# A change to a kernel

A Trainium2 kernel in raw Bass for eight cores. Each change is traced through the code before it is run; then its result is given, and at the end why.

## The inputs

The reference program's inputs, by name, type and shape, before any split over the cores:

~~~text
L0_attn_x: float32 [16, 256, 128]
L0_attn_in_proj_w: float32 [512, 128]
L0_attn_conv_w: float32 [256, 1, 4]
L0_attn_conv_b: float32 [256]
L0_attn_x_proj_w: float32 [40, 256]
L0_attn_dt_proj_w: float32 [256, 8]
L0_attn_dt_proj_b: float32 [256]
L0_attn_A_log: float32 [256, 16]
L0_attn_D: float32 [256]
L0_attn_out_proj_w: float32 [128, 256]
L0_attn_ln1_g: float32 [128]
L0_attn_ln1_b: float32 [128]
L0_attn_ln2_g: float32 [128]
L0_attn_ln2_b: float32 [128]
L0_attn_ffn_w1: float32 [512, 128]
L0_attn_ffn_b1: float32 [512]
L0_attn_ffn_w2: float32 [128, 512]
L0_attn_ffn_b2: float32 [128]
L0_ffn_Wg: float32 [8, 128, 512]
L0_ffn_Wu: float32 [8, 128, 512]
L0_ffn_Wd: float32 [8, 512, 128]
~~~

## The kernel

This version passes the check below. Parts that the changes do not touch are left out, as marked.

~~~python
from contextlib import ExitStack
import concourse.bass as bass
from concourse import mybir
F32 = mybir.dt.float32
F32R = mybir.dt.float32r
ALU = mybir.AluOpType
ACT = mybir.ActivationFunctionType
CORES = 8
P = 128
EPS = 1e-5
DMA = 16
TAPS = 4
NS = 16
# ... lines 14 to 24 stand in the diff
DVE_AT = {"scan 0": -4.22, "read 0": -4.11, "scan 1": -3.11, "read 1": -2.11, "scan 2": -1.12, "scan 3": -0.7,
          "scan 4": -0.65, "read 2": -0.16, "read 3": 0.53, "read 4": 0.59, "scan 5": 1.19, "add_quad 0": 1.64,
          "scan 6": 1.74, "read 5": 1.74, "scan 7": 1.84, "read 6": 2.64, "scan 8": 2.74, "read 7": 2.95,
          "scan 9": 3.44, "scan 10": 3.63, "read 8": 3.64, "add_quad 1": 3.64, "read 9": 4.24, "read 10": 4.44,
          "scan 11": 4.84, "scan 12": 5.43, "read 11": 6.42, "scan 13": 6.52, "scan 14": 6.63, "read 12": 6.67,
          "add_quad 2": 6.73, "scan 15": 7.04, "read 13": 7.05, "read 14": 7.14, "read 15": 8.99,
          "add_quad 3": 8.991, "gate": 9.64, "norm2": 10.03, "norm2_end": 11.311, "norm3": 13.56,
          "norm3_end": 13.561, "split_x": 14.42, "norm4": 18.92, "norm4_end": 19.67}
ACT_AT = {"split_hi 5": 2.5, "split_hi 6": 3, "split_down 0": 8.36, "split_down 1": 9, "split_hi 7": 9.39,
# ... lines 34 to 41 stand in the diff
           "split_down 7": 15.99}
def placed(table, start, end):
    for key in sorted((k for k, at in table.items() if start <= at < end), key=table.get):
        name, *numbers = key.split()
        yield name, [int(n) for n in numbers]
def build(nc, x, packed, conv_rows, win, xproj, rank_w, wout, w1, w2, ffn_b2, wg, wu, wd, bc_dram, out):
    NCH, L, DM = x.shape
    NE, _, FF = wg.shape
    NJ = L // P
    DI = win.shape[1] // 2
    NT = DI // P
    WIDE = NT * L
    FT = FF // P
    PAIRS = NE * FT // 2
    FFT = w1.shape[1] // P
    BC = 2 * NS
# ... lines 58 to 64 stand in the diff
    SPLITS = range(PAIRS - 2, NCH * PAIRS - 2)
    assert DM == P and NT == 2 and NCH == 2 and NJ == 2 and WIDE == 512
    with ExitStack() as ctx:
        def sb(name, shape, dt=F32):
            return ctx.enter_context(nc.sbuf_tensor(name, shape, dt))
        def bank(name):
            return ctx.enter_context(nc.psum_tensor(name, [P, 512], F32))
        def sem(name):
            return ctx.enter_context(nc.semaphore(name))
        par = sb("par", [P, PACKED])
        a_neg = sb("a_neg", [P, NT, NS])
        win_sb = sb("win_sb", [P, 2 * DI])
        wconv = sb("wconv", [P, TAPS, DI])
        xproj_sb = sb("xproj_sb", [P, NT, XP])
        wdt = sb("wdt", [P, NT, DI])
        bc_raw = sb("bc_raw", [BC, L])
# ... lines 81 to 88 left out
        ident = sb("ident", [P, P])
        ident_r = sb("ident_r", [P, P], F32R)
        diag_d = sb("diag_d", [P, NT, P])
        idle = sb("idle", [P, 256], mybir.dt.bfloat16)
# ... lines 93 to 99 stand in the diff
        xnT = sb("xnT", [P, NCH, TAPS - 1 + L])
        xc = sb("xc", [P, NCH, WIDE])
        sz = sb("sz", [P, NCH, WIDE])
        bc = sb("bc", [XP, NCH, L], F32R)
# ... lines 104 to 122 stand in the diff
        hT = sb("hT", [P, L])
        fh = wconv
        x_hi = sb("x_hi", [P, NCH, L], F32R)
        x_lo = sb("x_lo", [P, NCH, L], F32R)
        sg = sb("sg", [P, 2, 2 * L])
# ... lines 128 to 135 left out
        ps_u = [bank("ps_u0"), bank("ps_u1")]
        ps_m = bank("ps_m")
        ps_b = bank("ps_b")
# ... lines 139 to 156 stand in the diff
        w_hi_made, w_lo_made = [sem(f"w_hi_made{e}") for e in range(NE)], sem("w_lo_made")
        wd_hi_made, wd_lo_made = sem("wd_hi_made"), sem("wd_lo_made")
        ln_steps = [sem(f"ln_steps{k}") for k in range(4)]
        ln_var = [sem(f"ln_var{k}") for k in range(4)]
        ln_rstd = [sem(f"ln_rstd{k}") for k in range(4)]
        ln_done = [sem(f"ln_done{k}") for k in range(4)]
        turned = [sem(f"turned{k}") for k in range(4)]
# ... lines 164 to 172 stand in the diff
        y2_ready, out_done, x1_ready, xs_ready, hT_ready, xs1_ready = (
            sem("y2_ready"), sem("out_done"), sem("x1_ready"), sem("xs_ready"), sem("hT_ready"), sem("xs1_ready"))
        ffn1_done, fh_ready, ffn2_done, x2_ready = sem("ffn1_done"), sem("fh_ready"), sem("ffn2_done"), sem("x2_ready")
        x_hi_ready, x_lo_ready = sem("x_hi_ready"), sem("x_lo_ready")
        gates_full, ups_full, silu_ready, hm_ready, hm_hi_ready, hm_lo_ready, down_done = (
            sem("gates_full"), sem("ups_full"), sem("silu_ready"), sem("hm_ready"), sem("hm_hi_ready"),
            sem("hm_lo_ready"), sem("down_done"))
        yT_ready, res_ready = sem("yT_ready"), sem("res_ready")
        def col(name, k=0):
            return par[:, PACK[name][0] + k:PACK[name][0] + k + 1]
        def tile(t):
            return slice(t * L, (t + 1) * L)
        def blk(j):
# ... lines 186 to 193 stand in the diff
        def twice(a):
            return a.unsqueeze(1).to_broadcast([P, NT, L])
        def both(a):
            return a.rearrange("p (t l) -> p t l", t=NT)
        block = ctx.enter_context(nc.Block())
        @block.sync
        def _(sp):
            def load_expert(e):
                if e >= STAGE_RING:
                    sp.wait_ge(w_hi_made[e - STAGE_RING], 1)
                since(sp, w_lo_made, e - STAGE_RING + 1)
                slot = w_stage[:, e % STAGE_RING, :, :]
                done = stage_loaded[e % STAGE_RING]
                sp.dma_start(slot[:, 0, :], wg[e, :, :]).then_inc(done, DMA)
                sp.dma_start(slot[:, 1, :], wu[e, :, :]).then_inc(done, DMA)
            def load_down(e):
# ... lines 210 to 216 stand in the diff
                g = c * NQ + q
                since(sp, w_ready, 2 * (g - B_RING) + 1)
# ... lines 219 to 229 stand in the diff
            def load_x(c):
                sp.dma_start(xf[:, c, :, :], x[c, :, :].rearrange("(j p) d -> p j d", p=P)).then_inc(x_loaded[c], DMA)
            load_x(0)
# ... lines 233 to 238 stand in the diff
            store_bc(0)
            for q in range(2, B_RING):
                load_b(0, q)
            sp.dma_start(wout_sb[:, :, :], wout.rearrange("(t p) n -> p t n", p=P)).then_inc(tailw_loaded, DMA)
            sp.dma_start(w1_sb[:, :], w1).then_inc(tailw_loaded, DMA)
            sp.dma_start(w2_sb[:, :, :], w2.rearrange("(k p) n -> p k n", p=P)).then_inc(tailw_loaded, DMA)
            for q in range(B_RING, NQ):
                load_b(0, q)
            load_expert(3)
            for e in range(4):
                load_down(e)
            load_expert(4)
# ... lines 251 to 263 stand in the diff
            for c in range(NCH):
                store(c)
            sp.wait_ge(stored, DMA * NCH)
        @block.tensor
        def _(pe):
            mm = nc.tensor.matmul
            def turn(k, c, dst, src):
                for j in range(NJ):
                    last = nc.tensor.transpose(dst[:, blk(j)], src[:, blk(j)], ident[:, :])
                last.then_inc(turned[k], 1)
            def wake(times, dst):
                pe.wait_ge(zeroed, 1)
                for _ in range(times):
                    mm(dst[:, 0:256], idle[:, 0:P], idle[:, :], start=True, stop=True)
            def turn1(c):
# ... lines 279 to 298 stand in the diff
                if c == 0:
# ... lines 300 to 306 stand in the diff
                last.then_inc(z_done, 1)
            def x_proj(c):
                pe.wait_ge(xc_ready, NT * (c + 1))
# ... lines 310 to 312 left out
                for t in range(NT):
                    last = mm(ps_m[0:XP, 0:L], xproj_sb[:, t, :], xc[:, c, tile(t)], start=(t == 0), stop=(t == NT - 1))
                last.then_inc(xproj_done, 1)
            def fold_dt():
                pe.wait_ge(rank_loaded, DMA)
# ... lines 318 to 329 stand in the diff
                    pe.wait_ge(wdt_ready, 1)
                for t, dst in enumerate((ps_y, ps_c)):
                    last = mm(dst[:, 0:L], wdt[:, k, blk(t)], xc[:, 0, tile(k)], start=(k == 0), stop=(k == NT - 1))
                    if k == NT - 1:
                        last.then_inc(dt_done, 1)
            def dt_second():
                pe.wait_ge(xc_ready, 2 * NT)
                for k in range(NT):
                    for t in range(NT):
                        last = mm(ps_m[:, tile(t)], wdt[:, k, blk(t)], xc[:, 1, tile(k)], start=(k == 0 and t == 0),
                                  stop=(k == NT - 1 and t == NT - 1))
                last.then_inc(dt_done, NT)
            def spread(dst, c, n0, s):
                for i in range(2):
                    last = mm(dst[:, tile(i)], pick_r[:, n0 + i:n0 + i + 1].to_broadcast([XP, P]), bc[:, c, :],
                              start=True, stop=True)
                last.then_inc(s, 1)
# ... lines 347 to 362 stand in the diff
                    pe.wait_ge(diag_made, NT)
                    for t in range(NT):
# ... lines 365 to 376 stand in the diff
            def out_proj(c, dst):
                if c == 0:
                    pe.wait_ge(scanned, NS)
# ... lines 380 to 382 left out
                for j in range(NJ):
                    for t in range(NT):
                        last = mm(dst[:, blk(j)], y2[:, t * L + j * P:t * L + (j + 1) * P], wout_sb[:, t, :],
# ... lines 386 to 394 left out
            def ffn2(c, f, dst):
                pe.wait_ge(fh_ready, FFT * c + f + 1)
                for j in range(NJ):
                    last = mm(dst[:, blk(j)], fh[:, f, blk(j)], w2_sb[:, f, :], start=(c == 1 and f == 0 and j == 0),
# ... lines 399 to 401 left out
            def up(c, p):
# ... lines 403 to 408 left out
                for part, dst, s in ((0, ps_g[p % 2], gates_full), (1, ps_u[p % 2], ups_full)):
                    for i in range(2):
# ... lines 411 to 415 left out
                        last = mm(dst[:, tile(i)], w_hi[:, e, part, f], x_lo[:, c, :], start=False, stop=True)
                    last.then_inc(s, 1)
            def down(c, p):
# ... lines 419 to 434 left out
                for i in range(2):
                    f, t, stop = blk(2 * half + i), tile(i), g in (PAIRS - 1, SPLITS.stop - 1) and i == 1
                    if split:
                        mm(acc, wd_hi[:, e, f], hm_hi[:, p % 2, t], start=False, stop=False)
                        mm(acc, wd_hi[:, e, f], hm_lo[:, p % 2, t], start=False, stop=False)
                        last = mm(acc, wd_lo[:, e, f], hm_hi[:, p % 2, t], start=False, stop=stop)
                    else:
                        last = mm(acc, w_down[:, e, f], hm[:, p % 2, t], start=False, stop=stop)
                last.then_inc(down_done, 1)
            def down_turned(p, dst):
# ... lines 445 to 449 left out
                for i in range(2):
                    for j in range(NJ):
                        last = mm(dst[:, blk(j)], hm[:, p % 2, i * L + j * P:i * L + (j + 1) * P],
                                  w_down[:, e, blk(2 * half + i)], start=(p == PAIRS - 2 and i == 0 and j == 0),
                                  stop=(p == PAIRS - 1 and i == 1 and j == NJ - 1))
                last.then_inc(down_done, 1)
            def add_turned(dst):
                pe.wait_ge(yT_ready, NCH)
                for j in range(NJ):
                    mm(dst[:, blk(j)], yT[:, blk(j)], ident[:, :], start=False, stop=False)
# ... lines 460 to 497 stand in the diff
            turn23(1, 0, ps_u[0])
            pe.wait_ge(xs_ready, 1)
            add_in(xs[:, 0, :].rearrange("p (j d) -> p j d", d=DM), ps_g[0])
            wake(3, ps_m)
# ... lines 502 to 507 left out
            wake(20, ps_m)
            turn23(2, 0, ps_g[1])
            wake(7, ps_m)
            def beside(start, end):
# ... lines 512 to 517 stand in the diff
                        turn23(1, 1, ps_c)
                    if name == "ffn1":
                        ffn1(1, i, (ps_y, ps_b)[i % 2])
# ... lines 521 to 536 left out
        def _(act):
            fn = nc.scalar.activation
            def evac1(c):
                act.wait_ge(turned[0], c + 1)
# ... lines 541 to 548 stand in the diff
                fn(sz[:, c, :], ps_m[:, :], ACT.Copy).then_inc(z_copied, 1)
            def silu_z(c):
                act.wait_ge(z_copied, c + 1)
                fn(sz[:, c, :], sz[:, c, :], ACT.Silu).then_inc(sz_ready, 1)
            def softplus(c):
                nc.scalar.preload_act_table_set("softplus")
                for t in range(NT):
                    act.wait_ge(dt_done, t + 1 if c == 0 else 2 * NT)
                    src = (ps_y, ps_c)[t][:, 0:L] if c == 0 else ps_m[:, tile(t)]
                    fn(dt[:, c, tile(t)], src, ACT.Softplus, bias=col("dt_b", t)).then_inc(dt_ready, 1)
                nc.scalar.preload_act_table_set("exp_and_others")
            def exps(c, n):
# ... lines 561 to 566 stand in the diff
                if c == 0:
                    since(act, scanned, n - DA0_RING + 1)
                elif n >= DA_RING:
                    act.wait_ge(scanned, NS + n - DA_RING + 1)
                for t in range(NT):
                    dst = ps_dA[n % DA0_RING][:, t * L + 1:(t + 1) * L] if c == 0 else dA[:, n % DA_RING, t, 1:L]
                    last = fn(dst, dt[:, c, t * L + 1:(t + 1) * L], ACT.Exp, scale=a_neg[:, t, n:n + 1])
                last.then_inc(dA_ready, 1)
            def copy_b(q):
                if q == 0:
                    act.wait_ge(w_first, 1)
                    fn(b_rep[:, 0, L:2 * L], ps_b[:, L:2 * L], ACT.Copy).then_inc(b_copied, 1)
# ... lines 579 to 584 stand in the diff
            def diag(t):
                act.wait_ge(ident_made, 1)
                fn(diag_d[:, t, :], ident[:, :], ACT.Copy, scale=col("D", t)).then_inc(diag_made, 1)
            def evac2(c, src):
                act.wait_ge(turned[1], c + 1)
                fn(hT[:, :], src[:, 0:L], ACT.Identity, scale=col("g2"), bias=col("b2")).then_inc(hT_ready, 1)
# ... lines 591 to 600 left out
            def split_down(k):
# ... lines 602 to 604 left out
                fn(wd_hi[:, e, :], w_down[:, e, :], ACT.Copy).then_inc(wd_hi_made, 1)
            def silu(c, p):
                g = c * PAIRS + p
                act.wait_ge(gates_full, g + 1)
                since(act, hm_ready, g - 1)
# ... lines 610 to 615 stand in the diff
                fn(hm_hi[:, g % 2, :], hm[:, g % 2, :], ACT.Copy).then_inc(hm_hi_ready, 1)
            def take_sum(c):
# ... lines 618 to 624 stand in the diff
            nc.scalar.preload_act_table_set("exp_and_others")
            act.wait_ge(par_loaded, DMA)
            lo, hi = PACK["A_log"]
            fn(a_neg[:, :, :].rearrange("p t n -> p (t n)"), par[:, lo:hi], ACT.Exp).then_inc(a_exp, 1)
# ... lines 629 to 636 left out
            for n in range(NS):
# ... lines 638 to 644 left out
                if n == 8:
                    nc.scalar.preload_act_table_set("silu_and_others")
                    for t in range(NT):
# ... lines 648 to 654 stand in the diff
                split_hi(e)
            for n in range(NS):
# ... lines 657 to 679 left out
        def _(dve):
            tt, ts, stt = nc.vector.tensor_tensor, nc.vector.tensor_scalar, nc.vector.scalar_tensor_tensor
            def ln_stats(k, c, src):
                for j in range(NJ):
                    last = nc.vector.bn_stats(stats[:, k, c, j, :], src[:, blk(j)])
                last.then_inc(ln_steps[k], 1)
                dve.wait_ge(ln_steps[k], 2 * c + 1)
                for j in range(NJ):
                    last = nc.vector.bn_aggr(mv[:, k, c, j, :], stats[:, k, c, j, :])
# ... lines 689 to 691 left out
            def ln_norm(k, c, dst, src):
                dve.wait_ge(ln_rstd[k], c + 1)
                for j in range(NJ):
                    last = ts(dst[:, j, :], src[:, blk(j)], mv[:, k, c, j, 0:1], rstd[:, k, c, j:j + 1],
# ... lines 696 to 702 left out
            def evac1(c):
                dve.wait_ge(turned[0], c + 1)
                dve.wait_ge(par_loaded, DMA)
# ... lines 706 to 765 stand in the diff
            def add_quad(r):
# ... lines 767 to 777 stand in the diff
                dve.wait_ge(z_done, NCH)
                since(dve, out_done, c)
                if c:
                    for t in range(NT):
                        stt(y2[:, tile(t)], xc[:, c, tile(t)], col("D", t), ps_y[:, tile(t)], ALU.mult, ALU.add).then_inc(dx_added, 1)
# ... lines 783 to 832 left out
            def hm_low(g):
# ... lines 834 to 836 left out
                tt(hm_lo[:, g % 2, :], hm[:, g % 2, :], hm_hi[:, g % 2, :].bitcast(F32), ALU.subtract).then_inc(hm_lo_ready, 1)
            def norm4(c, src):
                if c == 0:
                    dve.wait_ge(turned[3], 1)
                else:
                    dve.wait_ge(down_done, NCH * PAIRS)
# ... lines 843 to 869 stand in the diff
                        scan(1, *numbers)
                    if name == "read":
                        read(1, *numbers)
# ... lines 873 to 915 left out
            norm4_end(1, ps_b)
        @block.gpsimd
        def _(pool):
            tt = nc.gpsimd.tensor_tensor
# ... lines 920 to 943 stand in the diff
                    pool.wait_ge(x_loaded[c], DMA)
                    tt(xb[:, c, :, :], xf[:, c, :, :], b2_rows[:, :].unsqueeze(1).to_broadcast([P, NJ, DM]),
                       ALU.add).then_inc(xb_ready, 1)
            def residuals():
                pool.wait_ge(xb_ready, NCH)
                pool.wait_ge(x1_ready, 1)
                tt(xs[:, 1, :], x1[:, :], xb[:, 1, :, :].rearrange("p j d -> p (j d)"), ALU.add).then_inc(xs1_ready, 1)
            def split_lo(e):
                pool.wait_ge(w_hi_made[e], 1)
                tt(w_lo[:, e, :, :], w_stage[:, e % STAGE_RING, :, :], w_hi[:, e, :, :].bitcast(F32),
                   ALU.subtract).then_inc(w_lo_made, 1)
# ... lines 955 to 960 stand in the diff
            nc.gpsimd.memset(pick[:, :], 0.0).then_inc(pick_steps, 1)
            pool.wait_ge(consts_made, 1)
            pool.wait_ge(pick_steps, 2)
            nc.gpsimd.affine_select(out=ident[:, :], in_=ident[:, :], compare_op=ALU.not_equal, fill=1.0,
                                    base=0, pattern=[[-1, P]], channel_multiplier=1).then_inc(ident_made, 1)
            rsqrt(0, 0)
            for part in range(2):
                nc.gpsimd.affine_select(out=pick[:, :], in_=pick[:, :], compare_op=ALU.not_equal, fill=1.0,
                                        base=-part * LO, pattern=[[-1, BC]], channel_multiplier=1).then_inc(pick_steps, 1)
                pool.wait_ge(pick_steps, 3 + part)
            pool.wait_ge(ident_made, 1)
# ... lines 972 to 988 stand in the diff
                for name, numbers in placed(POOL_AT, n, n + 1):
                    if name == "rsqrt":
                        rsqrt(*numbers)
# ... lines 992 to 1003 left out
def kernel(L0_attn_x, L0_attn_in_proj_w, L0_attn_conv_w, L0_attn_conv_b, L0_attn_x_proj_w, L0_attn_dt_proj_w,
# ... lines 1005 to 1010 left out
    def channels(a, tail=1):
        a = np.asarray(a).reshape(-1, P, tail)
        return a.transpose(1, 0, 2).reshape(P, -1)
    parts = {
# ... lines 1015 to 1020 stand in the diff
    dtw = np.asarray(L0_attn_dt_proj_w).T
    rank = dtw.shape[0]
# ... lines 1023 to 1044 left out
    bc_dram = nc.dram_tensor("bc_dram", (per, 2 * NS, x.shape[1]), F32).ap()
# ... lines 1046 to 1048 left out
~~~

## The check

Each version is built for the chip and then run in the instruction-level simulator with its race detector on. The run must end, and the outputs must be finite and agree with the reference within bounds. A version can fail by a data race, a semaphore race, a deadlock, NaN or inf, wrong values, a read of memory that it has not written, or a refusal by the build. The simulator fills memory that was never written with NaN and refuses most reads of bytes that still belong to an earlier tile. The race detector takes semaphore waits and drains, with what follows from them, as order. Queue order serves between TensorE's matmuls and transposes, except in the row-tile case below; on another engine it does not order a compute instruction's write after an earlier compute instruction's read, whatever the distance. It also counts as data races, when nothing orders them, two engines on one PSUM bank and 32-partition quadrant, reads included; two matmuls from different row tiles of one tiling mode into one bank and quadrant; and two Pool instructions in which different Q7 cores both read or both write the same 16 partitions, the cores being counted from each operand's start partition. A wait on an engine's compute instruction covers its earlier compute instructions. Most reads of SBUF or PSUM bytes last written under another tensor's name are refused, padding included.

## Change 1, to the kernel above

~~~diff
--- before.py
+++ after.py
@@ -14,11 +14,12 @@
 PACK = {}
 _at = 0
 for _name, _n in (("g1", 1), ("b1", 1), ("g2", 1), ("b2", 1), ("conv_b", 2),
-                  ("dt_b", 2), ("D", 2), ("ffn_b1", 4), ("A_log", 32)):
+                  ("dt_b", 2), ("D", 2), ("conv_w", 8), ("ffn_b1", 4), ("A_log", 32)):
     PACK[_name] = (_at, _at + _n)
     _at += _n
 PACKED = _at
-PE_AT = {"sum_quad 0": 3.5, "sum_quad 1": 5.86, "sum_quad 2": 8.5, "sum_quad 3": 10.39, "out_proj": 11.14,
+PE_AT = {"spread_c 2": 0.1, "spread_c 3": 1.5, "spread_c 4": 2.6, "spread_c 5": 3.7, "spread_c 6": 5.1,
+         "spread_c 7": 7.1, "sum_quad 0": 3.5, "sum_quad 1": 5.86, "sum_quad 2": 8.5, "sum_quad 3": 10.39, "out_proj": 11.14,
          "turn_h": 12.78, "ffn1 0": 13.001, "ffn1 1": 13.05, "ffn2 0": 13.13, "ffn1 2": 13.252,
          "ffn2 1": 13.253, "ffn1 3": 13.253, "ffn2 2": 13.752, "ffn2 3": 13.86,
          "turn_x": 15.2, "turn_y": 18.22}
@@ -34,8 +35,8 @@
           "split_down 2": 10, "split_down 3": 11.25, "split_down 4": 11.25, "turned_h": 12.25, "relu 0": 12.35,
           "relu 1": 12.59, "relu 2": 12.98, "relu 3": 13.001, "split_down 5": 13.5, "split_down 6": 14.25,
           "split_down 7": 14.5, "high_x": 14.78, "take_sum": 17.14}
-POOL_AT = {"rsqrt 1 0": -0.89, "split_lo 4": 3.5, "rsqrt 2 0": 4.11, "first 0": 5.5, "second 0": 7.25, "first 1": 9.11,
-           "second 1": 11, "first 2": 14.5, "second 2": 15.74, "split_lo 5": 15.74, "first 3": 15.74,
+POOL_AT = {"rsqrt 1 0": 2.5, "split_lo 3": 15.1, "split_lo 4": 15.2, "rsqrt 2 0": 13.5, "first 0": 15.21, "second 0": 15.22, "first 1": 15.3,
+           "second 1": 15.4, "first 2": 15.5, "second 2": 15.74, "split_lo 5": 15.74, "first 3": 15.74,
            "split_lo 6": 15.74, "split_lo 7": 15.74, "split_down 0": 15.741, "residuals": 15.742,
            "rsqrt 1 1": 15.743, "split_down 1": 15.75, "split_down 2": 15.753, "split_down 3": 15.9,
            "split_down 4": 15.91, "rsqrt 2 1": 15.99, "split_down 5": 15.99, "split_down 6": 15.99,
@@ -58,7 +59,7 @@
     XP = xproj.shape[1]
     RANK = rank_w.shape[0]
     LO = 64
-    DA_RING, W_RING, H_RING, HC_RING, STAGE_RING, B_RING, C_RING = 14, 6, 3, 4, 3, 4, 4
+    DA_RING, STAGE_RING, B_RING = 15, 3, 4
     NQ = NS // 2
     NR = NS // 4
     TOTAL = NCH * NS
@@ -93,7 +94,6 @@
         pick = sb("pick", [XP, BC])
         pick_r = sb("pick_r", [XP, BC], F32R)
         minus_half = sb("minus_half", [P, NJ])
-        ones = sb("ones", [1, P])
         xf = sb("xf", [P, NCH, NJ, DM])
         xb = sb("xb", [P, NCH, NJ, DM])
         xn = sb("xn", [P, NCH, NJ, DM])
@@ -104,19 +104,17 @@
         dt = sb("dt", [P, NCH, WIDE])
         u = sb("u", [P, NCH, WIDE])
         b_rep = sb("b_rep", [P, B_RING, 2 * L])
-        c_rep = sb("c_rep", [P, C_RING, 2 * L])
         with ExitStack() as scans_only:
             dA = scans_only.enter_context(nc.sbuf_tensor("dA", [P, DA_RING, NT, L], F32))
-            w = scans_only.enter_context(nc.sbuf_tensor("w", [P, W_RING, WIDE], F32))
+            state = scans_only.enter_context(nc.sbuf_tensor("state", [P, NS, WIDE], F32))
         wd_hi = sb("wd_hi", [P, NE, FF], F32R)
         wd_lo = sb("wd_lo", [P, NE, FF], F32R)
         hm_hi = sb("hm_hi", [P, 2, 2 * L], F32R)
         hm_lo = sb("hm_lo", [P, 2, 2 * L], F32R)
-        assert 2 * NE * FF + 4 * 2 * L == (DA_RING + W_RING) * WIDE
-        h = sb("h", [P, H_RING, WIDE])
-        hc = sb("hc", [P, HC_RING, WIDE])
-        tap_row = hc[0:1, 0:2, :].rearrange("p a n -> p (a n)")
-        rank_sb = hc[0:RANK, 2, :]
+        past = DA_RING + NS - (2 * NE * FF + 4 * 2 * L) // WIDE
+        sb("past", [P, past * WIDE])
+        taps = state[:, 8:10, :].rearrange("p a (k d) -> p (a k) d", d=DI)
+        rank_sb = state[0:RANK, 10, :]
         y2 = win_sb
         x1 = sb("x1", [P, L])
         xs = dt[:, :, 0:L]
@@ -139,18 +137,17 @@
         ps_c = bank("ps_c")
         ps_y = bank("ps_y")
         ps_cs = [ps_c, ps_b]
-        ps_taps = [ps_b, ps_c]
         ps_dA = [ps_g[0], ps_u[0], ps_u[1], ps_g[1]]
         DA0_RING = len(ps_dA)
         par_loaded, win_loaded, winz_loaded = sem("par_loaded"), sem("win_loaded"), sem("winz_loaded")
-        taps_loaded, taps_spread, ones_made, ps_zeroed = sem("taps_loaded"), sem("taps_spread"), sem("ones_made"), sem("ps_zeroed")
+        taps_loaded, ps_zeroed, xi_done, conv_steps, conv0_done = (
+            sem("taps_loaded"), sem("ps_zeroed"), sem("xi_done"), sem("conv_steps"), sem("conv0_done"))
         xproj_loaded, rank_loaded, tailw_loaded, b2_loaded, xb_ready = sem("xproj_loaded"), sem("rank_loaded"), sem("tailw_loaded"), sem("b2_loaded"), sem("xb_ready")
         x_loaded = [sem(f"x_loaded{c}") for c in range(NCH)]
         stage_loaded = [sem(f"stage_loaded{r}") for r in range(STAGE_RING)]
         wd_loaded = [sem(f"wd_loaded{e}") for e in range(NE)]
         bc_stored, stored = sem("bc_stored"), sem("stored")
         b_loaded = [sem(f"b_loaded{r}") for r in range(B_RING)]
-        c_loaded = [sem(f"c_loaded{r}") for r in range(C_RING)]
         zeroed, ident_made, consts_made, pick_steps = sem("zeroed"), sem("ident_made"), sem("consts_made"), sem("pick_steps")
         a_exp, a_made, diag_made = sem("a_exp"), sem("a_made"), sem("diag_made")
         wconv_made, wdt_done, wdt_ready = sem("wconv_made"), sem("wdt_done"), sem("wdt_ready")
@@ -164,9 +161,11 @@
         xnT_ready, conv_done, z_done, xc_ready, sz_ready = (
             sem("xnT_ready"), sem("conv_done"), sem("z_done"), sem("xc_ready"), sem("sz_ready"))
         z_copied = sem("z_copied")
-        xproj_done, bc_hi, bc_ready, dt_done = sem("xproj_done"), sem("bc_hi"), sem("bc_ready"), sem("dt_done")
-        dt_ready, u_ready = sem("dt_ready"), sem("u_ready")
-        b_spread, b_copied, bc_rows, c_spread = sem("b_spread"), sem("b_copied"), sem("bc_rows"), sem("c_spread")
+        xproj_done, bc_ready, dt_done = sem("xproj_done"), sem("bc_ready"), sem("dt_done")
+        bc_hi = [sem(f"bc_hi{c}") for c in range(NCH)]
+        dt_ready, u_ready, u1_ready = sem("dt_ready"), sem("u_ready"), sem("u1_ready")
+        b_spread, b_copied, c_spread = sem("b_spread"), sem("b_copied"), sem("c_spread")
+        bc_rows = [sem(f"bc_rows{c}") for c in range(NCH)]
         w_first, dA_ready, w_ready, scanned, read_out, y_summed, dx_added, first_added, second_added, quad_added = (
             sem("w_first"), sem("dA_ready"), sem("w_ready"), sem("scanned"), sem("read_out"), sem("y_summed"), sem("dx_added"),
             sem("first_added"), [sem("second_added_pool"), sem("second_added_dve")], sem("quad_added"))
@@ -186,8 +185,6 @@
             return slice(j * P, (j + 1) * P)
         def split_turn(e):
             return (e - SPLITS.start // 2) % NE
-        def slot(c, n):
-            return hc[:, (n + c * (n // 4)) % HC_RING, :]
         def since(eng, s, value):
             if value > 0:
                 eng.wait_ge(s, value)
@@ -210,7 +207,7 @@
                 sp.dma_start(w_down[:, e, :].rearrange("p (k d) -> p k d", d=DM),
                              wd[e, :, :].rearrange("(k p) d -> p k d", p=P)).then_inc(wd_loaded[e], DMA)
             def store_bc(c):
-                sp.wait_ge(bc_rows, c + 1)
+                sp.wait_ge(bc_rows[c], 1)
                 sp.dma_start(bc_dram[c, :, :], bc_raw[:, :]).then_inc(bc_stored, DMA)
                 sp.wait_ge(bc_stored, DMA * (c + 1))
             def load_b(c, q):
@@ -219,11 +216,6 @@
                 sp.dma_start(b_rep[:, g % B_RING, :].rearrange("p (i l) -> p i l", i=2),
                              bc_dram[c, 2 * q:2 * q + 2, :].unsqueeze(0).to_broadcast([P, 2, L])
                              ).then_inc(b_loaded[g % B_RING], DMA)
-            def load_c(q):
-                since(sp, read_out, NS + 2 * (q - C_RING + 1) if q >= C_RING else 0)
-                sp.dma_start(c_rep[:, q % C_RING, :].rearrange("p (i l) -> p i l", i=2),
-                             bc_dram[1, NS + 2 * q:NS + 2 * q + 2, :].unsqueeze(0).to_broadcast([P, 2, L])
-                             ).then_inc(c_loaded[q % C_RING], DMA)
             def store(c):
                 sp.wait_ge(res_ready, c + 1)
                 sp.dma_start(out[c, :, :].rearrange("(j p) d -> p j d", p=P), res[:, c, :, :]).then_inc(stored, DMA)
@@ -233,6 +225,7 @@
             sp.dma_start(win_sb[:, 0:DI], win[:, 0:DI]).then_inc(win_loaded, DMA)
             load_x(1)
             sp.dma_start(xproj_sb[:, :, :], xproj.rearrange("(t p) n -> p t n", p=P)).then_inc(xproj_loaded, DMA)
+            sp.dma_start(taps.rearrange("p k d -> p (k d)"), conv_rows.to_broadcast([P, TAPS * DI])).then_inc(taps_loaded, DMA)
             sp.dma_start(win_sb[:, DI:2 * DI], win[:, DI:2 * DI]).then_inc(winz_loaded, DMA)
             for e in range(STAGE_RING):
                 load_expert(e)
@@ -251,13 +244,11 @@
             store_bc(1)
             for q in range(B_RING):
                 load_b(1, q)
-                load_c(q)
             load_expert(5)
             for e in range(4, NE):
                 load_down(e)
             for q in range(B_RING, NQ):
                 load_b(1, q)
-                load_c(q)
                 if q == NQ - 3:
                     load_expert(6)
                     load_expert(7)
@@ -279,20 +270,20 @@
                 pe.wait_ge(ln_done[0], c + 1)
                 pe.wait_ge(ident_made, 1)
                 turn(0, c, ps_g[c], xn[:, c, :, :].rearrange("p j d -> p (j d)"))
-            def conv(c, t):
+            def x_in(t):
                 if t == 0:
-                    pe.wait_ge(xnT_ready, c + 1)
-                    since(pe, z_copied, c)
-                for k in range(TAPS):
-                    if c == 0:
-                        pe.wait_ge(wconv_made, k + 1)
-                        last = mm(ps_u[t][:, 0:L], wconv[:, k, blk(t)], xnT[:, c, k:k + L],
-                                  start=(k == 0), stop=(k == TAPS - 1))
-                    else:
-                        last = mm(ps_m[:, tile(t)], wconv[:, k, blk(t)], xnT[:, c, k:k + L],
+                    pe.wait_ge(xnT_ready, 1)
+                    pe.wait_ge(win_loaded, DMA)
+                mm(ps_u[t][:, 0:L], win_sb[:, blk(t)], xnT[:, 0, TAPS - 1:], start=True, stop=True).then_inc(xi_done, 1)
+            def conv():
+                pe.wait_ge(xnT_ready, NCH)
+                pe.wait_ge(z_copied, 1)
+                pe.wait_ge(wconv_made, TAPS)
+                for t in range(NT):
+                    for k in range(TAPS):
+                        last = mm(ps_m[:, tile(t)], wconv[:, k, blk(t)], xnT[:, 1, k:k + L],
                                   start=(t == 0 and k == 0), stop=(t == NT - 1 and k == TAPS - 1))
-                if c == 0 or t == NT - 1:
-                    last.then_inc(conv_done, 1)
+                last.then_inc(conv_done, 1)
             def z(c):
                 pe.wait_ge(xnT_ready, c + 1)
                 pe.wait_ge(winz_loaded, DMA)
@@ -300,7 +291,7 @@
                     pe.wait_ge(b_copied, 2)
                 else:
                     pe.wait_ge(bc_ready, NCH)
-                    pe.wait_ge(bc_rows, NCH)
+                    pe.wait_ge(bc_rows[1], 1)
                 for t in range(NT):
                     last = mm(ps_m[:, tile(t)], win_sb[:, DI + t * P:DI + (t + 1) * P],
                               xnT[:, c, TAPS - 1:], start=True, stop=True)
@@ -318,12 +309,6 @@
                 for t in range(NT):
                     last = mm(ps_m[:, tile(t)], rank_sb[:, blk(t)], rank_sb[:, DI:2 * DI], start=True, stop=True)
                 last.then_inc(wdt_done, 1)
-            def spread_taps():
-                pe.wait_ge(ones_made, 1)
-                pe.wait_ge(taps_loaded, DMA)
-                for i in range(2):
-                    last = mm(ps_taps[i][:, :], ones[:, :], tap_row[:, i * 2 * DI:(i + 1) * 2 * DI], start=True, stop=True)
-                last.then_inc(taps_spread, 1)
             def dt_first(k):
                 pe.wait_ge(xc_ready, k + 1)
                 if k == 0:
@@ -347,16 +332,17 @@
             def spread_b(q):
                 pe.wait_ge(bc_ready, 1)
                 if q == 1:
-                    pe.wait_ge(bc_rows, 1)
+                    pe.wait_ge(bc_rows[0], 1)
                 spread((ps_b, ps_m)[q], 0, 2 * q, b_spread)
-            def spread_c(q):
-                pe.wait_ge(bc_ready, 1)
-                if q == 0:
+            def spread_c(c, q):
+                g = c * NQ + q
+                pe.wait_ge(bc_ready, c + 1)
+                if g == 0:
                     pe.wait_ge(dt_ready, NT)
-                if q == 1:
+                if g == 1:
                     pe.wait_ge(b_copied, 1)
-                since(pe, read_out, 2 * (q - 1))
-                spread(ps_cs[q % 2], 0, NS + 2 * q, c_spread)
+                since(pe, read_out, 2 * (g - 1))
+                spread(ps_cs[q % 2], c, NS + 2 * q, c_spread)
             def sum_y(q):
                 if q == 0:
                     pe.wait_ge(dt_ready, NT)
@@ -365,12 +351,12 @@
                         mm(ps_y[:, tile(t)], diag_d[:, t, :], xc[:, 0, tile(t)], start=(t == 0), stop=False)
                 for n in (2 * q, 2 * q + 1):
                     pe.wait_ge(read_out, n + 1)
-                    mm(ps_y[:, :], ident[:, :], slot(0, n), start=False, stop=n == NS - 1).then_inc(y_summed, 1)
+                    mm(ps_y[:, :], ident[:, :], state[:, n, :], start=False, stop=n == NS - 1).then_inc(y_summed, 1)
             def sum_quad(r):
                 if r == 0:
                     pe.wait_ge(y2_ready, 1)
                 pe.wait_ge(quad_added, r + 1)
-                mm(ps_y[:, :], ident[:, :], slot(1, 4 * r), start=(r == 0), stop=(r == NR - 1)).then_inc(y_summed, 1)
+                mm(ps_y[:, :], ident[:, :], state[:, 4 * r, :], start=(r == 0), stop=(r == NR - 1)).then_inc(y_summed, 1)
             def add_in(a, dst):
                 for j in range(NJ):
                     mm(dst[:, blk(j)], ident[:, :], a[:, j, :], start=(j == 0), stop=False)
@@ -460,38 +446,37 @@
             def turn4(c, dst):
                 pe.wait_ge(yT_ready, c + 1)
                 turn(3, c, dst, yT)
-            def front(c):
-                for t in range(NT):
-                    conv(c, t)
             wake(16, ps_y)
-            spread_taps()
             fold_dt()
-            wake(1, ps_y)
+            wake(4, ps_y)
             turn1(0)
-            wake(4, ps_y)
-            front(0)
+            wake(5, ps_y)
+            for t in range(NT):
+                x_in(t)
             dt_first(0)
-            turn1(1)
             dt_first(1)
             x_proj(0)
+            turn1(1)
             spread_b(0)
-            spread_c(0)
+            spread_c(0, 0)
             spread_b(1)
-            spread_c(1)
+            spread_c(0, 1)
             z(0)
             for q in range(NQ):
                 sum_y(q)
                 if q + 2 < NQ:
-                    spread_c(q + 2)
+                    spread_c(0, q + 2)
                 if q == 0:
-                    front(1)
+                    conv()
                 if q == 1:
                     dt_second()
                 if q == 3:
                     x_proj(1)
-                if q == 5:
+                if q == 6:
                     z(1)
             out_proj(0, ps_g[0])
+            spread_c(1, 0)
+            spread_c(1, 1)
             pe.wait_ge(z_copied, NCH)
             wake(24, ps_m)
             pe.wait_ge(dt_ready, NT * NCH)
@@ -512,6 +497,8 @@
                 for name, (i, *_) in ((name, numbers or [0]) for name, numbers in placed(PE_AT, start, end)):
                     if name == "sum_quad":
                         sum_quad(i)
+                    if name == "spread_c":
+                        spread_c(1, i)
                     if name == "out_proj":
                         out_proj(1, ps_b)
                     if name == "turn_h":
@@ -541,8 +528,12 @@
                 act.wait_ge(par_loaded, DMA)
                 fn(xnT[:, c, TAPS - 1:], ps_g[c][:, 0:L], ACT.Identity, scale=col("g1"), bias=col("b1")).then_inc(xnT_ready, 1)
             def silu_x(c, t):
-                act.wait_ge(conv_done, t + 1 if c == 0 else NT + 1)
-                src = ps_u[t][:, 0:L] if c == 0 else ps_m[:, tile(t)]
+                if c == 0:
+                    act.wait_ge(conv0_done, t + 1)
+                    src = sg[:, 0, tile(t)]
+                else:
+                    act.wait_ge(conv_done, 1)
+                    src = ps_m[:, tile(t)]
                 fn(xc[:, c, tile(t)], src, ACT.Silu, bias=col("conv_b", t)).then_inc(xc_ready, 1)
             def copy_z(c):
                 act.wait_ge(z_done, c + 1)
@@ -561,6 +552,8 @@
                 act.wait_ge(dt_ready, NT * (c + 1))
                 if n == 0 and c == 0:
                     act.wait_ge(a_made, 1)
+                    act.wait_ge(ps_zeroed, DA0_RING - 1)
+                if n == DA0_RING - 1 and c == 0:
                     act.wait_ge(ps_zeroed, DA0_RING)
                 if n == 0 and c == 1:
                     act.wait_ge(zeroed, 3)
@@ -579,6 +572,13 @@
                 else:
                     act.wait_ge(b_spread, 2)
                     fn(b_rep[:, 1, :], ps_m[:, :], ACT.Copy).then_inc(b_copied, 1)
+            def high_bc():
+                act.wait_ge(xproj_done, NCH)
+                fn(bc[:, 1, :], ps_m[0:XP, 0:L], ACT.Copy).then_inc(bc_hi[1], 1)
+            def rows_bc():
+                act.wait_ge(bc_ready, NCH)
+                act.wait_ge(bc_stored, DMA)
+                fn(bc_raw[:, :], ps_m[0:BC, 0:L], ACT.Copy).then_inc(bc_rows[1], 1)
             def take_wdt():
                 act.wait_ge(wdt_done, 1)
                 fn(wdt[:, :, :].rearrange("p t n -> p (t n)"), ps_m[:, :], ACT.Copy).then_inc(wdt_ready, 1)
@@ -610,6 +610,8 @@
                 fn(sg[:, p % 2, :], ps_g[p % 2][:, :], ACT.Silu).then_inc(silu_ready, 1)
             def hm_high(g):
                 act.wait_ge(hm_ready, g + 1)
+                if g == SPLITS.start:
+                    act.wait_ge(y_summed, NS + NR)
                 if g - 2 in SPLITS:
                     act.wait_ge(down_done, g - 1)
                     act.wait_ge(hm_lo_ready, g - 1 - SPLITS.start)
@@ -618,7 +620,6 @@
                 act.wait_ge(down_done, (PAIRS, SPLITS.stop)[c])
                 since(act, turned[3], c)
                 fn(yT[:, :], ps_m[:, 0:L], ACT.Copy).then_inc(yT_ready, 1)
-            act.dma_start(tap_row[:, :], conv_rows).then_inc(taps_loaded, DMA)
             act.dma_start(par[:, :], packed).then_inc(par_loaded, DMA)
             act.dma_start(rank_sb[:, :], rank_w).then_inc(rank_loaded, DMA)
             act.dma_start(b2_rows[:, :], ffn_b2).then_inc(b2_loaded, DMA)
@@ -648,7 +649,11 @@
                         silu_x(1, t)
                     silu_z(0)
                     softplus(1)
-                if n == 12:
+                if n == 10:
+                    high_bc()
+                if n == 11:
+                    rows_bc()
+                if n == 13:
                     split_hi(2)
             copy_z(1)
             for e in range(3, 5):
@@ -706,60 +711,49 @@
                 ts(xnT[:, c, TAPS - 1:], ps_g[c][:, 0:L], col("g1"), col("b1"), ALU.mult, ALU.add).then_inc(xnT_ready, 1)
             def norm1_end(c):
                 ln_norm(0, c, xn[:, c, :, :], flat(c)).then_inc(ln_done[0], 1)
-            def scale_taps():
-                dve.wait_ge(win_loaded, DMA)
-                dve.wait_ge(taps_spread, 1)
-                for k in range(TAPS):
-                    tt(wconv[:, k, :], win_sb[:, 0:DI], ps_taps[k // 2][:, (k % 2) * DI:(k % 2 + 1) * DI],
-                       ALU.mult).then_inc(wconv_made, 1)
-            def zero_ps():
-                dve.wait_ge(xc_ready, NT)
-                dve.wait_ge(xnT_ready, NCH)
-                for b in ps_dA:
-                    nc.vector.memset(both(b[:, :])[:, :, 0:1], 0.0).then_inc(ps_zeroed, 1)
-            def split_bc(c):
-                dve.wait_ge(xproj_done, c + 1)
-                nc.vector.tensor_copy(bc[:, c, :], ps_m[0:XP, 0:L]).then_inc(bc_hi, 1)
-                dve.wait_ge(bc_hi, c + 1)
+            def conv(t):
+                acc, xi = sg[:, 0, tile(t)], ps_u[t][:, 0:L]
+                dve.wait_ge(xi_done, t + 1)
+                dve.wait_ge(par_loaded, DMA)
+                ts(acc, xi, col("conv_w", TAPS * t + TAPS - 1), None, ALU.mult).then_inc(conv_steps, 1)
+                for k in range(1, TAPS):
+                    dve.wait_ge(conv_steps, (TAPS - 1) * t + k)
+                    stt(acc[:, k:L], xi[:, 0:L - k], col("conv_w", TAPS * t + TAPS - 1 - k), acc[:, k:L],
+                        ALU.mult, ALU.add).then_inc(conv_steps if k < TAPS - 1 else conv0_done, 1)
+            def zero_ps(i):
+                if i == 0:
+                    dve.wait_ge(xnT_ready, 1)
+                    dve.wait_ge(conv0_done, NT)
+                if i == DA0_RING - 1:
+                    dve.wait_ge(xnT_ready, NCH)
+                nc.vector.memset(both(ps_dA[i][:, :])[:, :, 0:1], 0.0).then_inc(ps_zeroed, 1)
+            def low_bc(c):
+                dve.wait_ge(bc_hi[c], 1)
                 tt(bc[LO:XP, c, :], ps_m[LO:XP, 0:L], bc[LO:XP, c, :].bitcast(F32), ALU.subtract).then_inc(bc_ready, 1)
-                since(dve, bc_stored, DMA * c)
-                nc.vector.tensor_copy(bc_raw[:, :], ps_m[0:BC, 0:L]).then_inc(bc_rows, 1)
+            def split_bc():
+                dve.wait_ge(xproj_done, 1)
+                nc.vector.tensor_copy(bc[:, 0, :], ps_m[0:XP, 0:L]).then_inc(bc_hi[0], 1)
+                low_bc(0)
+                nc.vector.tensor_copy(bc_raw[:, :], ps_m[0:BC, 0:L]).then_inc(bc_rows[0], 1)
+            def dt_x():
+                dve.wait_ge(dt_ready, NT)
+                tt(u[:, 0, :], dt[:, 0, :], xc[:, 0, :], ALU.mult).then_inc(u_ready, 1)
             def dbx():
                 dve.wait_ge(u_ready, 1)
                 dve.wait_ge(b_spread, 1)
-                tt(both(w[:, 0, :]), both(u[:, 0, :]), twice(ps_b[:, 0:L]), ALU.mult).then_inc(w_first, 1)
+                tt(both(state[:, 0, :]), both(u[:, 0, :]), twice(ps_b[:, 0:L]), ALU.mult).then_inc(w_first, 1)
             def scan(c, n):
                 g = c * NS + n
                 dve.wait_ge(dA_ready, g + 1)
                 dve.wait_ge(*((w_ready, g) if g else (w_first, 1)))
-                since(dve, read_out, g - H_RING + 1)
                 decay = ps_dA[n % DA0_RING][:, :] if c == 0 else dA[:, n % DA_RING, :, :].rearrange("p t l -> p (t l)")
-                nc.vector.tensor_tensor_scan(h[:, g % H_RING, :], decay, w[:, g % W_RING, :], 0.0, ALU.mult, ALU.add).then_inc(scanned, 1)
+                nc.vector.tensor_tensor_scan(state[:, n, :], decay, state[:, n, :], 0.0, ALU.mult, ALU.add).then_inc(scanned, 1)
             def read(c, n):
                 g = c * NS + n
                 dve.wait_ge(scanned, g + 1)
                 q = n // 2
-                if c == 0:
-                    dve.wait_ge(c_spread, q + 1)
-                    c_pair = ps_cs[q % 2]
-                else:
-                    dve.wait_ge(c_loaded[q % C_RING], DMA * (q // C_RING + 1))
-                    c_pair = c_rep[:, q % C_RING, :]
-                r, i = divmod(n, 4)
-                if c == 0 or r == 0:
-                    since(dve, y_summed, g - HC_RING + 1)
-                elif i == 0:
-                    dve.wait_ge(first_added, r)
-                elif i == 1:
-                    dve.wait_ge(quad_added, r)
-                elif i == 2:
-                    dve.wait_ge(second_added[0], r)
-                else:
-                    dve.wait_ge(y_summed, NS + r)
-                tt(both(slot(c, n)), both(h[:, g % H_RING, :]), twice(c_pair[:, tile(n % 2)]), ALU.mult).then_inc(read_out, 1)
-            def scans(c, q):
-                scan(c, 2 * q)
-                scan(c, 2 * q + 1)
+                dve.wait_ge(c_spread, c * NQ + q + 1)
+                tt(both(state[:, n, :]), both(state[:, n, :]), twice(ps_cs[q % 2][:, tile(n % 2)]), ALU.mult).then_inc(read_out, 1)
             def reads(c, q):
                 read(c, 2 * q)
                 read(c, 2 * q + 1)
@@ -767,11 +761,11 @@
                 dve.wait_ge(first_added, r + 1)
                 if r == NR - 1:
                     dve.wait_ge(read_out, TOTAL)
-                    tt(slot(1, 4 * r + 2), slot(1, 4 * r + 2), slot(1, 4 * r + 3), ALU.add).then_inc(second_added[1], 1)
+                    tt(state[:, 4 * r + 2, :], state[:, 4 * r + 2, :], state[:, 4 * r + 3, :], ALU.add).then_inc(second_added[1], 1)
                     dve.wait_ge(second_added[1], 1)
                 else:
                     dve.wait_ge(second_added[0], r + 1)
-                tt(slot(1, 4 * r), slot(1, 4 * r), slot(1, 4 * r + 2), ALU.add).then_inc(quad_added, 1)
+                tt(state[:, 4 * r, :], state[:, 4 * r, :], state[:, 4 * r + 2, :], ALU.add).then_inc(quad_added, 1)
             def gate(c):
                 dve.wait_ge(y_summed, NS + c * NR)
                 dve.wait_ge(sz_ready, c + 1)
@@ -843,27 +837,37 @@
                 ln_stats(3, c, src[:, 0:L])
             def norm4_end(c, src):
                 ln_norm(3, c, res[:, c, :, :], src[:, 0:L]).then_inc(res_ready, 1)
-            nc.vector.memset(ones[:, :], 1.0).then_inc(ones_made, 1)
             nc.vector.memset(idle[:, :], 0.0).then_inc(zeroed, 1)
             nc.vector.memset(dA[:, :, :, 0:1], 0.0).then_inc(zeroed, 1)
             nc.vector.memset(xnT[:, :, 0:TAPS - 1], 0.0).then_inc(zeroed, 1)
             norm1(0)
             norm1_end(0)
-            scale_taps()
             norm1(1)
             dve.wait_ge(a_exp, 1)
             ts(a_neg[:, :, :], a_neg[:, :, :], -1.0, None, ALU.mult).then_inc(a_made, 1)
+            for t in range(NT):
+                conv(t)
             norm1_end(1)
             split_hi(0)
-            evac1(1)
-            zero_ps()
-            split_bc(0)
+            for i in range(DA0_RING - 1):
+                zero_ps(i)
+            split_bc()
+            dt_x()
             dbx()
             for q in range(NQ):
-                scans(0, q)
-                reads(0, q)
+                if q == NQ - 1:
+                    for n in (2 * q, 2 * q + 1):
+                        scan(0, n)
+                        read(0, n)
+                else:
+                    scan(0, 2 * q)
+                    if q == 0:
+                        evac1(1)
+                        zero_ps(DA0_RING - 1)
+                    scan(0, 2 * q + 1)
+                    reads(0, q)
                 if q == 5:
-                    split_bc(1)
+                    low_bc(1)
             def beside(start, end):
                 for name, numbers in placed(DVE_AT, start, end):
                     if name == "scan":
@@ -920,24 +924,30 @@
             def rsqrt(k, c):
                 pool.wait_ge(ln_var[k], c + 1)
                 tt(rstd[:, k, c, :], ve[:, k, c, :], minus_half[:, :], ALU.pow).then_inc(ln_rstd[k], 1)
-            def dt_x(c):
-                pool.wait_ge(dt_ready, NT * (c + 1))
-                tt(u[:, c, :], dt[:, c, :], xc[:, c, :], ALU.mult).then_inc(u_ready, 1)
+            def scale_taps():
+                pool.wait_ge(win_loaded, DMA)
+                pool.wait_ge(taps_loaded, DMA)
+                for k in range(TAPS):
+                    tt(wconv[:, k, :], win_sb[:, 0:DI], taps[:, k, :], ALU.mult).then_inc(wconv_made, 1)
+            def dt_x():
+                pool.wait_ge(dt_ready, 2 * NT)
+                tt(u[:, 1, :], dt[:, 1, :], xc[:, 1, :], ALU.mult).then_inc(u1_ready, 1)
             def dbx(c, n):
                 g = c * NS + n
-                pool.wait_ge(u_ready, c + 1)
+                pool.wait_ge((u_ready, u1_ready)[c], 1)
                 q = c * NQ + n // 2
                 if q < 2:
                     pool.wait_ge(b_copied, q + 1)
                 else:
                     pool.wait_ge(b_loaded[q % B_RING], DMA * (q // B_RING + (q % B_RING > 1)))
-                since(pool, scanned, g - W_RING + 1)
-                tt(both(w[:, g % W_RING, :]), both(u[:, c, :]), twice(b_rep[:, q % B_RING, tile(n % 2)]),
+                if c:
+                    pool.wait_ge(y_summed, n + 1)
+                tt(both(state[:, n, :]), both(u[:, c, :]), twice(b_rep[:, q % B_RING, tile(n % 2)]),
                    ALU.mult).then_inc(w_ready, 1)
             def add(r, first, s):
                 n = 4 * r + first
                 pool.wait_ge(read_out, NS + n + 2)
-                tt(slot(1, n), slot(1, n), slot(1, n + 1), ALU.add).then_inc(s, 1)
+                tt(state[:, n, :], state[:, n, :], state[:, n + 1, :], ALU.add).then_inc(s, 1)
             def add_bias():
                 pool.wait_ge(b2_loaded, DMA)
                 for c in range(NCH):
@@ -955,6 +965,7 @@
             def split_down(k):
                 e = (SPLITS.start // 2 + k) % NE
                 pool.wait_ge(wd_hi_made, k + 1)
+                pool.wait_ge(y_summed, NS + NR)
                 tt(wd_lo[:, e, :], w_down[:, e, :], wd_hi[:, e, :].bitcast(F32), ALU.subtract).then_inc(wd_lo_made, 1)
             nc.gpsimd.memset(minus_half[:, :], -0.5).then_inc(consts_made, 1)
             nc.gpsimd.memset(ident[:, :], 0.0).then_inc(pick_steps, 1)
@@ -972,17 +983,16 @@
             nc.gpsimd.tensor_copy(pick_r[:, :], pick[:, :]).then_inc(consts_made, 1)
             nc.gpsimd.tensor_copy(ident_r[:, :], ident[:, :]).then_inc(consts_made, 1)
             rsqrt(0, 1)
+            scale_taps()
             split_lo(0)
-            dt_x(0)
             for n in range(1, NS):
                 dbx(0, n)
                 if n == 4:
                     add_bias()
                 if n == 8:
                     split_lo(1)
-            dt_x(1)
-            for e in range(2, 4):
-                split_lo(e)
+            dt_x()
+            split_lo(2)
             for n in range(-1, NS):
                 if n >= 0:
                     dbx(1, n)
@@ -1015,6 +1025,7 @@
         "g1": channels(L0_attn_ln1_g), "b1": channels(L0_attn_ln1_b),
         "g2": channels(L0_attn_ln2_g), "b2": channels(L0_attn_ln2_b),
         "conv_b": channels(L0_attn_conv_b), "dt_b": channels(L0_attn_dt_proj_b), "D": channels(L0_attn_D),
+        "conv_w": channels(L0_attn_conv_w, TAPS),
         "ffn_b1": channels(L0_attn_ffn_b1), "A_log": channels(L0_attn_A_log, NS),
     }
     xp = np.asarray(L0_attn_x_proj_w)
~~~

### Trace

1. Hunks in order.
- PACK and PE_AT: a `conv_w` column block; `spread_c 2`..`7` placed on PE.
- POOL_AT: `rsqrt 1 0` to 2.5, `split_lo 3` added at 15.1, `split_lo 4` moved from 3.5 to 15.2, adds moved to 15.2 and after.
- Rings: W, H, HC and C rings go; DA_RING is 15; `state` has 16 slots.
- Tensors: `ones`, `c_rep`, `w`, `h`, `hc` go; `state`, `past`, and the view `taps` arrive; `rank_sb` moves from `hc` to `state`.
- Semaphores: `xi_done`, `conv_steps`, `conv0_done`, `u1_ready`; `bc_hi` and `bc_rows` become lists.
- SP: `load_c` goes, a broadcast load of `taps` arrives.
- PE: `x_in`, a one-chunk `conv`, `spread_c(c, q)`, sums from `state`.
- ACT: `high_bc`, `rows_bc`, new waits in `exps` and `hm_high`.
- DVE: `conv`, `zero_ps(i)`, `low_bc`, `dt_x`, scan and read in place.
- Pool: `scale_taps`, `dt_x` for chunk 1, `dbx` into `state`, the fixed `split_lo` calls cut to 0, 1, 2.
- Host: `conv_w` packed.

2. Overlay of `state`. With PAIRS = 16 and 512-float units, `2 * NE * FF + 4 * 2 * L` is 8192 + 2048, or 20 units, agreeing with the old 14 + 6. Now 15 + 16 = 31, so `past` is 11 units. `wd_hi` lies on units 0-7 (dA), `wd_lo` on 8-15 (dA 8-14 and state 0), `hm_hi` on state 1-2, `hm_lo` on state 3-4. Pool's `split_down` has `pool.wait_ge(y_summed, NS + NR)`, the last PE read of `state`; `hm_high` has the same wait at `g == SPLITS.start`, and `hm_low` reads what it makes. The ACT waits of `split_down` over dA are left out, so nothing is charged there.

3. Do `taps` and `rank_sb` collide with `dbx(0, n)`? `taps` is state 8-9, read by Pool's `scale_taps`, then rewritten by Pool's `dbx(0, 8)`; queue order alone does not cover a write after a read. For n = 8, q = 4 and the wait is `b_loaded[0]` at 16. That load is `load_b(0, 4)`, which waits `w_ready` at 2*(4-4)+1 = 1, the completion of `dbx(0, 1)`, issued after `scale_taps`. The order holds through SP and the DMA. `rank_sb` (state 10) is read by `fold_dt`; `wdt_done`, `wdt_ready`, `dt_done`, `dt_ready`, `u_ready` lead to Pool before it writes slot 10.

4. In-place scan and read. `scan(0, n)` waits `w_ready` at n (`w_first` at n = 0), `read` waits `scanned`, PE's `sum_y` waits `read_out` at n + 1 and increments `y_summed`. Chunk 1's `dbx(1, n)` waits `y_summed` at n + 1, so slot n is not overwritten early. First trip: `dbx(1, 0)` waits 1 and is the 16th `w_ready` increment, which `scan(1, 0)` wants with g = 16. Last trip: `dbx(1, 15)` waits 16 and gives 31. Counts agree.

5. Front of the kernel. `x_in` writes `ps_u[t]` and posts `xi_done`; DVE `conv(t)` waits t + 1. `conv_steps` reaches 3 per t: for t = 1 the waits are 4, 5, 6, each met by the preceding step. `conv0_done` rises once per t. `zero_ps(0)` waits both before touching the banks; ps_g[1] is zeroed only after `evac1(1)`, and `exps(0, 3)` waits 4.

6. SP order against the new Pool placement. In `load_expert(e)`: `since(sp, w_lo_made, e - STAGE_RING + 1)`, with STAGE_RING = 3. Expert 3 needs `w_lo_made` 1, expert 4 needs 2, expert 5 needs 3, expert 6 needs 4, expert 7 needs 5. Before the change, `split_lo(2)` and `split_lo(3)` ran ahead of the chunk 1 loop, and `split_lo 4` sat at 3.5. Now only `split_lo(0)`, `split_lo(1)` and `split_lo(2)` run ahead of it, which leaves `w_lo_made` at 3.

7. Where does `split_lo(3)` run now? The loop is `for n in range(-1, NS)`: first `dbx(1, n)` if n >= 0, then the entries of `placed(POOL_AT, n, n + 1)`. The key 15.1 falls in [15, 16), so `split_lo(3)` is issued in trip n = 15, behind `dbx(1, 15)`. Pool takes its queue in order: the Trainium skill's PSUM page calls the GpSimdE queue strict FIFO, so no wait further back is passed over.

8. Does SP need that increment before Pool can reach n = 15? SP's tail is `for q in range(B_RING, NQ)`: q = 4, 5, 6, 7. Each trip does `load_b(1, q)`, then `if q == NQ - 3:` (q = 5) `load_expert(6)` and `load_expert(7)`. So the SP order is load_b(1,4), load_b(1,5), load_expert(6), load_expert(7), load_b(1,6), load_b(1,7). `load_expert(6)` waits `w_hi_made[3]` and `w_lo_made` >= 4. With three increments made, SP stops there.

9. Pool by hand. `dbx(1, 0)` to `dbx(1, 7)` use groups 8-11, loaded before SP's stop. `dbx(1, 8)`: q = 12, `b_loaded[0]`, DMA*(3 + 0) = 48; groups 4, 8, 12 give 48, met by load_b(1,4). `dbx(1, 10)`: q = 13, `b_loaded[1]`, 48, met by load_b(1,5). `dbx(1, 12)`: q = 14, `b_loaded[2]`, DMA*(3 + 1) = 64. The loads of that slot are groups 2, 6, 10, 14; the first three give 48, and the fourth is load_b(1,6), behind `load_expert(6)` on SP. Pool waits for SP, and SP waits for `split_lo(3)`, three trips further along Pool's queue.

10. Could another increment of `w_lo_made` break the cycle? The only printed one is in Pool's `split_lo`, and POOL_AT places experts 3 to 7 no earlier than 15.1. No printed line puts load_b(1,6) on another queue. The cycle depends on neither speed nor schedule.

11. Other places, briefly. `spread_c` for chunk 1 uses g = 8 + q with `read_out` at 2*(g-1), two pairs deep on two banks. `high_bc`, `low_bc`, `rows_bc` follow `bc_hi[1]`, `bc_ready` 2 and `bc_stored`; the place of `exps(0, n)` relative to `rows_bc` is left out.

12. Weighing: the `state` aliases are covered. The cycle between SP at `load_expert(6)` and Pool at `dbx(1, 12)` is certain on every schedule; it leaves scan 12 of chunk 1 without its input. The forecast is a deadlock.

Verdict before the run: it deadlocks (chance of passing: 3 in 100).

### Result

The version deadlocked.

~~~text
DeadlockException: Deadlock detected!
simulate(): machine quiescent with 27 timeline(s) still parked — deadlock:
  core 0 I-117: parked on SemWait { wait: SyncWait { sync_type: semaphore, id: 150, ant_name: Some("w_lo_made"), wait_mode: sem_ge_imm, wait_value: Some(4), wait_reg: None }, receive_overhead_ns: 0 }
  core 0 I-1334: parked on SemWait { wait: SyncWait { sync_type: semaphore, id: 215, ant_name: Some("gates_full"), wait_mode: sem_ge_imm, wait_value: Some(1), wait_reg: None }, receive_overhead_ns: 8 }
  core 0 I-1756: parked on SemWait { wait: SyncWait { sync_type: semaphore, id: 163, ant_name: Some("ln_rstd2"), wait_mode: sem_ge_imm, wait_value: Some(1), wait_reg: None }, receive_overhead_ns: 7 }
  core 0 I-2234: parked on SemWait { wait: SyncWait { sync_type: semaphore, id: 130, ant_name: Some("b_loaded2"), wait_mode: sem_ge_imm, wait_value: Some(64), wait_reg: None }, receive_overhead_ns: 8 }
  core 0 I-390: parked on SemWait { wait: SyncWait { sync_type: semaphore, id: 167, ant_name: Some("ln_done2"), wait_mode: sem_ge_imm, wait_value: Some(1), wait_reg: None }, receive_overhead_ns: 29 }
[cut]
~~~

## Trying a fix

Steps 6 to 9 already found this fault. I-117 is SP in `load_expert(6)`, wanting `w_lo_made` 4; I-2234 is Pool in `dbx(1, 12)`, wanting `b_loaded2` 64. I-1756 (`ln_rstd2`) and I-390 (`ln_done2`) wait behind Pool's `rsqrt 2 0` at 13.5. Issuing SP's remaining B loads before experts 6 and 7 breaks the cycle and keeps the late splits.

~~~diff
--- before.py
+++ after.py
@@ -250,7 +250,6 @@
             for q in range(B_RING, NQ):
                 load_b(1, q)
-                if q == NQ - 3:
-                    load_expert(6)
-                    load_expert(7)
+            load_expert(6)
+            load_expert(7)
             for c in range(NCH):
                 store(c)
~~~

`load_b(1, 6)` and `load_b(1, 7)` need only `w_ready` 21 and 23, so Pool can reach trip 15; `split_lo(3)` and `split_lo(4)` then bring `w_lo_made` to 4 and 5 for SP. No count or space changes. Experts 6 and 7 are split within the feed-forward part, whose start needs Pool only up to 13.5. The main risk is a second fault in the parts that the deadlock kept from running, such as the `spread_c` banks beside left-out lines. Chance of passing: 77 in 100.

The patched version passed the check.

The run confirms that the cycle is gone and that nothing else on this path failed; the patched version was not run on a chip. The patch cures the fault and adds no wait. It gives up issuing experts 6 and 7 ahead of `load_b(1, 6)` and `load_b(1, 7)`. That Pool is needed only up to 13.5 before the feed-forward part rests partly on left-out lines.

## Why change 1 failed

The deciding rule comes from the code's waits and from the Trainium skill: GpSimd's queue is strict FIFO (PSUM page), and a DMA's wait is held on its issuing sequencer (DMA page). The original kernel has the same SP lines. There `range(2, 4)` raised the count before the loop, and `"split_lo 4": 3.5` covered expert 7. A chip would hang too; not run.

The trace in hindsight. The forecast was right. Steps 8 and 9 decided it, on the count that step 6 set up, and they hold.

Step 10 rested on printed lines only, for a second increment or another queue; the result settles that doubt. Steps 2 and 11 left open waits on lines left out, the ACT `split_down` waits and the place of `rows_bc`. The deadlock does not test the ACT `split_down` waits; the patched version passed, so the check reported no fault in either place.

To carry over. When a change moves a producer later on one in-order queue, list every wait on its count and check that no waiting queue holds, behind that wait, anything that the producer's queue needs, directly or through another queue, before it reaches the new place.
